# A change to a kernel

A Trainium2 kernel in Tile for eight cores. Each change is traced through the code before it is run; then its result is given, and at the end why.

## The inputs

From the reference program:

~~~python
kernel_name = 'mk_adaln_d1_jaxref_r4_a59ed6'
~~~

The reference program's inputs, by name, type and shape, before any split over the cores:

~~~text
L0_attn_x: bfloat16 [1, 2048, 1024]
L0_attn_A_log: bfloat16 [1024, 16]
L0_attn_D: bfloat16 [1024]
L0_attn_x_proj_w: bfloat16 [64, 1024]
L0_attn_dt_proj_w: bfloat16 [1024, 32]
L0_attn_dt_proj_b: bfloat16 [1024]
L0_ffn_gate_w: bfloat16 [2752, 1024]
L0_ffn_up_w: bfloat16 [2752, 1024]
L0_ffn_down_w: bfloat16 [1024, 2752]
L0_ffn_gate_a: bfloat16 [16, 1024]
L0_ffn_gate_b: bfloat16 [2752, 16]
L0_ffn_up_a: bfloat16 [16, 1024]
L0_ffn_up_b: bfloat16 [2752, 16]
L0_ffn_down_a: bfloat16 [16, 2752]
L0_ffn_down_b: bfloat16 [1024, 16]
L0_c: bfloat16 [1, 1024]
L0_wmod: bfloat16 [1024, 6144]
~~~

## The kernel

This version passes the check below.

~~~python
import concourse.bass as bass
import concourse.tile as tile
from concourse import mybir
from concourse.masks import make_identity
BF = mybir.dt.bfloat16
F32 = mybir.dt.float32
ALU = mybir.AluOpType
ACT = mybir.ActivationFunctionType
AX = mybir.AxisListType
GROUPS = [list(range(8))]
MESH = ("core_a", "core_b", "hbm")
D = 1024
NT = 2048
NS = 16
HO = 344
HS = [128, 128, 88]
EPS = 1e-5
CHUNKS = [512, 512, 512, 256, 256]
DVE_HC = (6, 7, 14, 15)
def input_shard_spec():
    return {
        "L0_attn_A_log": (MESH, None),
        "L0_attn_D": (MESH,),
        "L0_attn_dt_proj_w": (MESH, None),
        "L0_attn_dt_proj_b": (MESH,),
        "L0_ffn_gate_w": (MESH, None),
        "L0_ffn_up_w": (MESH, None),
        "L0_ffn_gate_b": (MESH, None),
        "L0_ffn_up_b": (MESH, None),
        "L0_ffn_down_w": (None, MESH),
        "L0_ffn_down_a": (None, MESH),
    }
def kernel(tc, ins, outs):
    nc = tc.nc
    pid = nc.partition_id()
    x = ins["L0_attn_x"]
    wmod = ins["L0_wmod"]
    out = outs[0]
    cst = tc.tile_pool(name="cst", bufs=1)
    scn = tc.tile_pool(name="scn", bufs=2)
    psp = tc.tile_pool(name="psp", bufs=1, space=bass.MemoryType.PSUM)
    with cst as cst, scn as scn, psp as psp:
        ident = cst.tile([128, 128], BF, name="ident")
        onec = cst.tile([128, 1], BF, name="onec")
        mhalf = cst.tile([128, 1], F32, name="mhalf")
        hn = cst.tile([128, NS, 512], BF, name="hn")
        hTo = cst.tile([128, NT], BF, name="hTo")
        xcol = cst.tile([128, 16, 128], BF, name="xcol")
        dt = cst.tile([128, NT], F32, name="dt")
        Aneg = cst.tile([128, NS], F32, name="Aneg")
        dtb = cst.tile([128, 1], F32, name="dtb")
        gao = cst.tile([128, 1], F32, name="gao")
        sbo = cst.tile([128, 1], F32, name="sbo")
        cbo = cst.tile([128, 1], F32, name="cbo")
        BT = cst.tile([128, 16, NS], BF, name="BT")
        dgD = cst.tile([128, 128], BF, name="dgD")
        Er = cst.tile([128, D], BF, name="Er")
        gT = cst.tile([128, 8, HO], BF, name="gT")
        uT = cst.tile([128, 8, HO], BF, name="uT")
        dT = cst.tile([128, 3, D], BF, name="dT")
        bc_dram = nc.dram_tensor("bc_dram", [16, 8, 256], BF)
        pro_cm = tc.tile_pool(name="pro", bufs=1)
        pro = pro_cm.__enter__()
        cT = pro.tile([128, 8], BF, name="cT")
        nc.sync.dma_start(out=cT[:], in_=ins["L0_c"][0, :].rearrange("(p k) -> p k", p=128))
        xn = pro.tile([128, 2, D], BF, name="xn")
        for a in range(2):
            nc.sync.dma_start(out=xn[:, a, :], in_=x[0, bass.ds(pid * 256 + 128 * a, 128), :])
        wm = pro.tile([128, 8, 256], BF, name="wm")
        nc.scalar.dma_start(out=wm[:], in_=wmod[:, bass.ds(pid * 256, 256)].rearrange("(p k) c -> p k c", p=128))
        wx = pro.tile([64, D], BF, name="wx")
        nc.sync.dma_start(out=wx[:], in_=ins["L0_attn_x_proj_w"][:, :])
        wg = pro.tile([128, 4, 8, 128], BF, name="wg")
        for j in range(1):
            nc.scalar.dma_start(out=wg[:, j], in_=wmod[:, bass.ds(pid * 128 + 2048 + 1024 * j, 128)].rearrange("(p k) c -> p k c", p=128))
        al = pro.tile([128, NS], BF, name="al")
        dd = pro.tile([128, 1], BF, name="dd")
        dw = pro.tile([128, 32], BF, name="dw")
        db_ = pro.tile([128, 1], BF, name="db_")
        nc.gpsimd.dma_start(out=dw[:], in_=ins["L0_attn_dt_proj_w"][:, :])
        nc.gpsimd.dma_start(out=db_[:], in_=ins["L0_attn_dt_proj_b"][:].rearrange("(p o) -> p o", o=1))
        nc.gpsimd.dma_start(out=al[:], in_=ins["L0_attn_A_log"][:, :])
        nc.gpsimd.dma_start(out=dd[:], in_=ins["L0_attn_D"][:].rearrange("(p o) -> p o", o=1))
        make_identity(nc, ident[:])
        nc.vector.memset(onec[:], 1.0 / 1024)
        nc.vector.memset(mhalf[:], -0.5)
        th = pro.tile([128, 8], F32, name="th")
        sc = pro.tile([128, 8], BF, name="sc")
        nc.scalar.activation(th[:], cT[:], ACT.Tanh, scale=0.5)
        nc.vector.tensor_scalar(th[:], th[:], 0.5, 0.5, ALU.mult, ALU.add)
        nc.vector.tensor_tensor(sc[:], th[:], cT[:], ALU.mult)
        mp = psp.tile([128, 2], F32, name="mp", tag="sm")
        for j in range(2):
            for k in range(8):
                nc.tensor.matmul(mp[:, j:j + 1], wm[:, k, 128 * j:128 * j + 128], sc[:, k:k + 1], start=(k == 0), stop=(k == 7))
        ms = pro.tile([128, 2], F32, name="ms")
        nc.vector.tensor_copy(ms[:], mp[:])
        mg = pro.tile([128, 8, 2], F32, name="mg")
        with tc.collective(replica_groups=GROUPS, shared_outs=[mg[:]], sems=1) as cc:
            inc = cc.remote_dma_broadcast_einops(mg[:], ms[:], remote_sem=cc.sems[0], repeat="R p f -> S p R f")
            cc.wait_inc(cc.sems[0], inc, acquire=[mg[:]])
        xh = pro.tile([128, 2, D], BF, name="xh")
        xhT = pro.tile([128, 8, 256], BF, name="xhT")
        for a in range(2):
            st = pro.tile([128, 2, 6], F32, name="st", tag="st", bufs=2)
            mv = pro.tile([128, 2], F32, name="mv", tag="mv", bufs=2)
            rs = pro.tile([128, 1], F32, name="rs", tag="rs", bufs=2)
            for q in range(2):
                nc.vector.bn_stats(st[:, q, :], xn[:, a, 512 * q:512 * q + 512])
            nc.vector.bn_aggr(mv[:], st[:])
            nc.vector.tensor_scalar(rs[:], mv[:, 1:2], EPS, None, ALU.add)
            nc.gpsimd.tensor_tensor(rs[:], rs[:], mhalf[:], ALU.pow)
            nc.vector.tensor_scalar(xh[:, a, :], xn[:, a, :], mv[:, 0:1], rs[:], ALU.subtract, ALU.mult)
        for k2 in range(4):
            hp = psp.tile([128, 2, 2, 128], BF, name="hp", tag="gu", bufs=3)
            for k in range(2):
                for a in range(2):
                    nc.tensor.transpose(hp[:, k, a, :], xh[:, a, 256 * k2 + 128 * k:256 * k2 + 128 * k + 128], ident[:])
            dst = xhT[:, 2 * k2:2 * k2 + 2, :]
            src = hp[:].rearrange("p k a t -> p k (a t)")
            if k2 % 2 == 0:
                nc.vector.tensor_copy(dst, src)
            else:
                nc.scalar.copy(dst, src)
        xhTo = pro.tile([128, 8, 256], BF, name="xhTo")
        with tc.collective(replica_groups=GROUPS, shared_outs=[xhTo[:]], sems=1, stream="a") as cc:
            inc = cc.remote_dma_broadcast_einops(xhTo[:], xhT[:], remote_sem=cc.sems[0], rearrange="R p S f -> S p R f")
            cc.wait_inc(cc.sems[0], inc, acquire=[xhTo[:]])
        wxT = pro.tile([128, 8, 64], BF, name="wxT")
        wxp = psp.tile([128, 8, 64], BF, name="wxp", tag="gu", bufs=3)
        for k in range(8):
            nc.tensor.transpose(wxp[:, k, :], wx[:, 128 * k:128 * k + 128], ident[0:64, 0:64])
        nc.scalar.copy(wxT[:], wxp[:])
        dwp = psp.tile([32, 128], BF, name="dwp", tag="gu", bufs=3)
        nc.tensor.transpose(dwp[:], dw[:], ident[:])
        dwT = pro.tile([32, 128], BF, name="dwT")
        nc.scalar.copy(dwT[:], dwp[:])
        nc.scalar.activation(Aneg[:], al[:], ACT.Exp)
        nc.gpsimd.tensor_scalar(Aneg[:], Aneg[:], -1.0, None, ALU.mult)
        nc.gpsimd.tensor_copy(dtb[:], db_[:])
        mall = mg[:].rearrange("p r j -> p (r j)")
        ca1 = pro.tile([128, 8], F32, name="ca1")
        sab = pro.tile([128, 8], BF, name="sab")
        nc.vector.tensor_scalar(ca1[:], mall[:, 8:16], 1.0, None, ALU.add)
        nc.vector.tensor_copy(sab[:], mall[:, 0:8])
        wxs = pro.tile([128, 8, 64], BF, name="wxs")
        nc.vector.tensor_tensor(wxs[:], wxT[:], ca1[:].rearrange("p k -> p k ()").to_broadcast([128, 8, 64]), ALU.mult)
        xb = psp.tile([64, 1], F32, name="xb", tag="sm")
        for k in range(8):
            nc.tensor.matmul(xb[:], wxT[:, k, :], sab[:, k:k + 1], start=(k == 0), stop=(k == 7))
        xbs = pro.tile([64, 1], F32, name="xbs")
        nc.vector.tensor_copy(xbs[:], xb[:])
        xpp = psp.tile([64, 256], F32, name="xpp", tag="gu", bufs=3)
        for k in range(8):
            nc.tensor.matmul(xpp[:], wxs[:, k, :], xhT[:, k, :], start=(k == 0), stop=(k == 7))
        xps = pro.tile([64, 256], BF, name="xps")
        nc.scalar.activation(xps[:], xpp[:], ACT.Identity, bias=xbs[:])
        xpd = pro.tile([48, 8, 256], BF, name="xpd")
        with tc.collective(replica_groups=GROUPS, shared_outs=[xpd[:], bc_dram[:]], sems=2, stream="b") as cc:
            inc = cc.remote_dma_broadcast_einops(xpd[:], xps[0:48, :], remote_sem=cc.sems[0], repeat="R p f -> S p R f")
            inc2 = cc.remote_dma_broadcast_einops(bc_dram[:], xps[48:64, :], remote_sem=cc.sems[1], repeat="R p f -> S p R f")
            cc.wait_inc(cc.sems[0], inc, acquire=[xpd[:]])
            cc.wait_inc(cc.sems[1], inc2, acquire=[bc_dram[:]])
        def clamp(dst, src, n, half):
            sg = pro.tile([128, 8], F32, name="sg", tag="sg", bufs=2)
            nc.vector.tensor_scalar(sg[:, :n], src, 0.0, None, ALU.is_ge)
            nc.vector.tensor_scalar(sg[:, :n], sg[:, :n], 2.0 * half, -1.0 * half, ALU.mult, ALU.add)
            ng = pro.tile([128, 8], F32, name="ng", tag="ng", bufs=2)
            nc.vector.tensor_scalar(ng[:, :n], src, -1.0, 0.25, ALU.mult, ALU.max)
            nc.vector.tensor_tensor(dst, src, ng[:, :n], ALU.max)
            nc.vector.tensor_tensor(dst, dst, sg[:, :n], ALU.mult)
        gp_ = psp.tile([128, 1], F32, name="gap", tag="sm")
        for k in range(8):
            nc.tensor.matmul(gp_[:], wg[:, 0, k, :], sc[:, k:k + 1], start=(k == 0), stop=(k == 7))
        gas = pro.tile([128, 1], F32, name="gas")
        nc.vector.tensor_copy(gas[:], gp_[:])
        clamp(gao[:], gas[:], 1, 1.0)
        gaD = pro.tile([128, 1], F32, name="gaD")
        nc.vector.tensor_tensor(gaD[:], gao[:], dd[:], ALU.mult)
        nc.vector.tensor_scalar(dgD[:], ident[:], gaD[:], None, ALU.mult)
        sao = pro.tile([128, 2], F32, name="sao")
        nc.vector.tensor_copy(sao[:, 0:1], mall[:, bass.ds(pid, 1)])
        nc.vector.tensor_scalar(sao[:, 1:2], mall[:, bass.ds(pid + 8, 1)], 1.0, None, ALU.add)
        xf = xhTo[:].rearrange("p r t -> p (r t)")
        for q in range(4):
            nc.vector.tensor_scalar(hTo[:, 512 * q:512 * q + 512], xf[:, 512 * q:512 * q + 512], sao[:, 1:2], sao[:, 0:1], ALU.mult, ALU.add)
        xd = xpd[:].rearrange("p r t -> p (r t)")
        for q in range(2):
            btp = psp.tile([128, 8, NS], BF, name="btp", tag="sm")
            for b in range(8):
                t_ = (8 * q + b) * 128
                nc.tensor.transpose(btp[:, b, :], xd[32:48, t_:t_ + 128], ident[32:48, 32:48])
            nc.vector.tensor_copy(BT[:, 8 * q:8 * q + 8, :], btp[:])
        for q in range(4):
            dp = psp.tile([128, 512], F32, name="dp", tag="gu", bufs=3)
            nc.tensor.matmul(dp[:], dwT[:], xd[0:32, 512 * q:512 * q + 512], start=True, stop=True)
            nc.scalar.activation(dt[:, 512 * q:512 * q + 512], dp[:], ACT.Softplus, bias=dtb[:])
        bcv = bc_dram[:].rearrange("k r t -> k (r t)")
        NCH = len(CHUNKS)
        T0 = [sum(CHUNKS[:c]) for c in range(NCH)]
        events = []
        state = {"ffn": None}
        def at(t, fn):
            events.append((t, len(events), fn))
        def run_until(t):
            while events:
                events.sort(key=lambda e: (e[0], e[1]))
                if events[0][0] > t:
                    return
                events.pop(0)[2]()
        us, uts, dgs, cts, ans, hcs, zs = {}, {}, {}, {}, {}, {}, {}
        def load_c(c, q):
            t0, T = T0[c], CHUNKS[c]
            ct = scn.tile([128, 4, 512], BF, name="Ct", tag="Ct", bufs=4)
            nc.sync.dma_start(out=ct[:, :, :T], in_=bcv[4 * q:4 * q + 4, t0:t0 + T].rearrange("n t -> () n t").to_broadcast([128, 4, T]))
            cts[c, q] = ct
        def make_u(c):
            t0, T = T0[c], CHUNKS[c]
            u = scn.tile([128, 512], BF, name="u", tag="u")
            nc.vector.scalar_tensor_tensor(u[:, :T], dt[:, t0:t0 + T], gao[:], hTo[:, t0:t0 + T], ALU.mult, ALU.mult)
            us[c] = u
        def make_ut(c):
            nb = CHUNKS[c] // 128
            utp = psp.tile([128, 4, 128], BF, name="utp", tag="sm")
            for b in range(nb):
                nc.tensor.transpose(utp[:, b, :], us[c][:, 128 * b:128 * b + 128], ident[:])
            ut = scn.tile([128, 4, 128], BF, name="ut", tag="ut")
            nc.scalar.copy(ut[:, :nb], utp[:, :nb])
            uts[c] = ut
        def make_dg(c, b):
            db = scn.tile([128, NS, 128], BF, name="db", tag="db", bufs=8)
            nc.gpsimd.affine_select(out=db[:], in_=BT[:, T0[c] // 128 + b, :].rearrange("p n -> p n ()").to_broadcast([128, NS, 128]), pattern=[[0, NS], [-1, 128]], base=0, channel_multiplier=1, compare_op=ALU.is_equal, fill=0.0)
            dgs[c, b] = db
        def exp_(c, n):
            t0, T = T0[c], CHUNKS[c]
            an = scn.tile([128, 512], F32, name="an", tag="an", bufs=5)
            nc.scalar.activation(an[:, :T], dt[:, t0:t0 + T], ACT.Exp, scale=Aneg[:, n:n + 1])
            ans[c, n] = an
        bps = {}
        def mul_b(c, n):
            nb = CHUNKS[c] // 128
            bp = psp.tile([128, 512], F32, name="bp", tag="b", bufs=3)
            for b in range(nb):
                nc.tensor.matmul(bp[:, 128 * b:128 * b + 128], uts[c][:, b, :], dgs[c, b][:, n, :], start=True, stop=True, skip_group_check=True)
            bps[c, n] = bp
        def scan_(c, n):
            T = CHUNKS[c]
            init = hn[:, n, CHUNKS[c - 1] - 1:CHUNKS[c - 1]] if c else 0.0
            nc.vector.tensor_tensor_scan(hn[:, n, :T], ans[c, n][:, :T], bps[c, n][:, :T], init, ALU.mult, ALU.add)
        def mul_c(c, n):
            T = CHUNKS[c]
            ct = cts[c, n // 4]
            if n in DVE_HC:
                if n % 2:
                    hc = scn.tile([128, 2, 512], BF, name="hcv", tag="hcv", bufs=2)
                    nc.vector.tensor_tensor(hc[:, :, :T], hn[:, n - 1:n + 1, :T], ct[:, n % 4 - 1:n % 4 + 1, :T], ALU.mult)
                    hcs[c, n - 1], hcs[c, n] = hc[:, 0, :T], hc[:, 1, :T]
            else:
                hc = scn.tile([128, 512], BF, name="hc", tag="hc", bufs=6)
                nc.gpsimd.tensor_tensor(hc[:, :T], hn[:, n, :T], ct[:, n % 4, :T], ALU.mult)
                hcs[c, n] = hc[:, :T]
        def sum_z(c, n):
            t0, T = T0[c], CHUNKS[c]
            nb = T // 128
            if n == 0:
                zs[c] = psp.tile([128, 512], F32, name="z", tag="z", bufs=1)
            z = zs[c]
            nc.tensor.matmul(z[:, :T], ident[:], hcs[c, n], start=(n == 0), stop=False, skip_group_check=True)
            if n == NS - 1:
                nc.tensor.matmul(z[:, :T], dgD[:], hTo[:, t0:t0 + T], start=False, stop=False, skip_group_check=True)
                for b in range(nb):
                    nc.tensor.matmul(z[:, 128 * b:128 * b + 128], xcol[:, t0 // 128 + b, :], ident[:], start=False, stop=(b == nb - 1), skip_group_check=True)
        def plan_ffn(c, now):
            ffn = state["ffn"]
            T = CHUNKS[c]
            t0 = T0[c]
            nb = T // 128
            f = T / 512
            z = zs[c]
            v = {}
            def stats():
                x1 = ffn.tile([128, 512], BF, name="x1", tag="x1", bufs=3)
                sq = ffn.tile([128, 512], BF, name="sq", tag="sq", bufs=1)
                nc.scalar.copy(x1[:, :T], z[:, :T])
                nc.scalar.activation(sq[:, :T], z[:, :T], ACT.Square)
                sp = psp.tile([128, 4, 2], F32, name="sp", tag="sm")
                for b in range(nb):
                    nc.tensor.matmul(sp[:, b, 0:1], x1[:, 128 * b:128 * b + 128], onec[:], start=True, stop=True, skip_group_check=True)
                    nc.tensor.matmul(sp[:, b, 1:2], sq[:, 128 * b:128 * b + 128], onec[:], start=True, stop=True, skip_group_check=True)
                v["x1"], v["sp"] = x1, sp
            def stats2():
                ss = ffn.tile([128, 4, 2], F32, name="ss", tag="ss", bufs=2)
                nc.vector.tensor_copy(ss[:, :nb], v["sp"][:, :nb])
                sg = ffn.tile([128, 64], F32, name="sg", tag="sg", bufs=2)
                sg = sg[:, :16 * nb].rearrange("p (r b f) -> p r b f", r=8, b=nb)
                with tc.collective(replica_groups=GROUPS, shared_outs=[sg], sems=1, stream="s") as cc:
                    inc = cc.remote_dma_broadcast_einops(sg, ss[:, :nb], remote_sem=cc.sems[0], repeat="R p b f -> S p R b f")
                    cc.wait_inc(cc.sems[0], inc, acquire=[sg])
                v["sg"] = sg
            def norm1():
                sr = ffn.tile([128, 4, 2], F32, name="sr", tag="sr", bufs=1)
                nc.vector.tensor_reduce(sr[:, :nb], v["sg"].rearrange("p r b f -> p b f r"), AX.X, ALU.add)
                m2 = ffn.tile([128, 4], F32, name="m2", tag="m2", bufs=1)
                nc.vector.tensor_tensor(m2[:, :nb], sr[:, :nb, 0], sr[:, :nb, 0], ALU.mult)
                rn = ffn.tile([128, 4], F32, name="rn", tag="rn", bufs=1)
                nc.vector.scalar_tensor_tensor(m2[:, :nb], sr[:, :nb, 1], EPS, m2[:, :nb], ALU.add, ALU.subtract)
                nc.gpsimd.tensor_tensor(rn[:, :nb], m2[:, :nb], mhalf[:].to_broadcast([128, nb]), ALU.pow)
                v["sr"], v["rn"] = sr, rn
            def norm2():
                sr, rn = v["sr"], v["rn"]
                rnb = ffn.tile([128, 2, 4], BF, name="rnb", tag="rnb", bufs=1)
                nc.vector.tensor_copy(rnb[:, 0, :nb], rn[:, :nb])
                nc.vector.scalar_tensor_tensor(rnb[:, 1, :nb], sr[:, :nb, 0], -1.0, rn[:, :nb], ALU.mult, ALU.mult)
                rb = psp.tile([128, 512], F32, name="rb", tag="gu", bufs=3)
                nb_ = psp.tile([128, 512], F32, name="nb", tag="gu", bufs=3)
                for j, ps in enumerate((rb, nb_)):
                    for b in range(nb):
                        nc.tensor.matmul(ps[:, 128 * b:128 * b + 128], rnb[:, j, b:b + 1].to_broadcast([128, 128]), ident[:], start=True, stop=True, skip_group_check=True)
                v["rb"], v["nb"] = rb, nb_
            def norm3():
                h2 = ffn.tile([128, 512], BF, name="h2", tag="h2", bufs=2)
                t1 = ffn.tile([128, 512], F32, name="t1", tag="t1", bufs=1)
                nc.vector.tensor_tensor(t1[:, :T], v["x1"][:, :T], v["rb"][:, :T], ALU.mult)
                nc.vector.tensor_tensor(t1[:, :T], t1[:, :T], v["nb"][:, :T], ALU.add)
                nc.scalar.activation(h2[:, :T], t1[:, :T], ACT.Identity, bias=sbo[:], scale=cbo[:])
                v["h2"] = h2
            def gather():
                ha = ffn.tile([128, 8 * 512], BF, name="ha", tag="ha", bufs=2)
                ha = ha[:, :8 * T].rearrange("p (r t) -> p r t", r=8)
                with tc.collective(replica_groups=GROUPS, shared_outs=[ha], sems=1, stream="h") as cc:
                    inc = cc.remote_dma_broadcast_einops(ha, v["h2"][:, :T], remote_sem=cc.sems[0], repeat="R p f -> S p R f")
                    cc.wait_inc(cc.sems[0], inc, acquire=[ha])
                v["ha"] = ha
                v["hid"] = ffn.tile([128, 3, 512], BF, name="hid", tag="hid", bufs=2)
            def mm(k3, W, key):
                m, c0 = HS[k3], 128 * k3
                ps = psp.tile([128, 512], F32, name="g" + key, tag="gu", bufs=3)
                for k in range(8):
                    nc.tensor.matmul(ps[:m, :T], W[:, k, c0:c0 + m], v["ha"][:, k, :], start=(k == 0), stop=(k == 7))
                v[key, k3] = ps
            def act_g(k3):
                m = HS[k3]
                tn = ffn.tile([128, 512], BF, name="tn", tag="tn", bufs=2)
                nc.scalar.activation(tn[:m, :T], v["g", k3][:m, :T], ACT.Tanh, scale=0.5)
                nc.vector.scalar_tensor_tensor(tn[:m, :T], tn[:m, :T], 1.0, v["g", k3][:m, :T], ALU.add, ALU.mult)
                v["t", k3] = tn
            def act_u(k3):
                m = HS[k3]
                uu = ffn.tile([128, 512], BF, name="uu", tag="uu", bufs=2)
                nc.scalar.copy(uu[:m, :T], v["u", k3][:m, :T])
                nc.vector.tensor_tensor(v["hid"][:m, k3, :T], v["t", k3][:m, :T], uu[:m, :T], ALU.mult)
            def down(b, hh):
                if b == 0 and hh == 0:
                    v["pt"] = ffn.tile([128, 4, D], BF, name="pt", tag="pt", bufs=2)
                dp = psp.tile([128, 512], F32, name="dpp", tag="gu", bufs=3)
                nc.tensor.matmul(dp[:], v["x1"][:, 128 * b:128 * b + 128], Er[:, 512 * hh:512 * hh + 512], start=True, stop=False)
                for k3 in range(3):
                    m = HS[k3]
                    nc.tensor.matmul(dp[:], v["hid"][:m, k3, 128 * b:128 * b + 128], dT[:m, k3, 512 * hh:512 * hh + 512], start=False, stop=(k3 == 2))
                v["d", b, hh] = dp
            def evac(b, hh):
                nc.scalar.copy(v["pt"][:, b, 512 * hh:512 * hh + 512], v["d", b, hh][:])
            def scatter():
                pt = v["pt"][:, :nb]
                ro = ffn.tile([16, 4, D], BF, name="ro", tag="ro", bufs=1)
                ro = ro[:, :nb]
                with tc.collective(replica_groups=GROUPS, shared_outs=[ro], shared_ins=[pt], sems=1, stream="r") as cc:
                    inc = cc.remote_dma_broadcast_einops(ro, pt, remote_sem=cc.sems[0], reduce="R (S i) b f -> S i b f", op=ALU.add)
                    cc.wait_inc(cc.sems[0], inc, acquire=[ro], acquire_for_writing=[pt])
                v["ro"] = ro
            def spread():
                og = ffn.tile([128, 4, D], BF, name="og", tag="og", bufs=1)
                og = og[:, :nb]
                with tc.collective(replica_groups=GROUPS, shared_outs=[og], sems=1, stream="o") as cc:
                    inc = cc.remote_dma_broadcast_einops(og, v["ro"], remote_sem=cc.sems[0], repeat="R i b f -> S (R i) b f")
                    cc.wait_inc(cc.sems[0], inc, acquire=[og])
                v["og"] = og
            def store():
                nc.sync.dma_start(out=out[0, t0:t0 + T, :].rearrange("(b p) d -> p b d", p=128), in_=v["og"])
            stats()
            at(now + 1.6, stats2)
            at(now + 5.0, norm1)
            at(now + 6.2, norm2)
            at(now + 7.2, norm3)
            at(now + 9.0, gather)
            t = max(now + 11.5 + 2.9 * f, state.get("pe", 0.0))
            q = 2.5 * f
            for k3 in range(3):
                at(t, lambda k3=k3: mm(k3, gT, "g"))
                at(t + q, lambda k3=k3: act_g(k3))
                at(t + q, lambda k3=k3: mm(k3, uT, "u"))
                at(t + 2 * q, lambda k3=k3: act_u(k3))
                t += 2 * q
            t += 1.2
            for b in range(nb):
                for hh in range(2):
                    at(t, lambda b=b, hh=hh: down(b, hh))
                    at(t + 1.3, lambda b=b, hh=hh: evac(b, hh))
                    t += 1.25
            state["pe"] = t
            t = max(t + 2.0, state.get("ro", 0.0))
            at(t, scatter)
            t += 2.5 + 5.8 * f
            t = max(t, state.get("og", 0.0))
            at(t, spread)
            state["ro"] = t + 0.1
            t += 2.0 + 2.9 * f
            at(t, store)
            state["og"] = t + 0.1
        p = {}
        def late_loads():
            p["raw"] = []
            p["la"] = []
            gub = p["gub"] = pro.tile([128, 2, 3, 16], BF, name="gub")
            for j, nm in enumerate(("gate", "up")):
                t = pro.tile([128, 3, D], BF, name="raw_" + nm)
                src = ins[f"L0_ffn_{nm}_w"]
                nc.sync.dma_start(out=t[:, 0:2], in_=src[0:256, :].rearrange("(k p) d -> p k d", p=128))
                nc.sync.dma_start(out=t[0:88, 2, :], in_=src[256:344, :])
                p["raw"].append(t)
                src = ins[f"L0_ffn_{nm}_b"]
                la = pro.tile([16, D], BF, name=f"la{j}")
                nc.sync.dma_start(out=gub[:, j, 0:2, :], in_=src[0:256, :].rearrange("(k p) r -> p k r", p=128))
                nc.sync.dma_start(out=gub[0:88, j, 2, :], in_=src[256:344, :])
                nc.sync.dma_start(out=la[:], in_=ins[f"L0_ffn_{nm}_a"][:, :])
                p["la"].append(la)
            for j in range(1, 4):
                nc.sync.dma_start(out=wg[:, j], in_=wmod[:, bass.ds(pid * 128 + 2048 + 1024 * j, 128)].rearrange("(p k) c -> p k c", p=128))
            rawd = p["rawd"] = pro.tile([128, 8, HO], BF, name="rawd")
            nc.sync.dma_start(out=rawd[:], in_=ins["L0_ffn_down_w"][:, :].rearrange("(k p) h -> p k h", p=128))
            lda = p["lda"] = pro.tile([16, HO], BF, name="lda")
            nc.sync.dma_start(out=lda[:], in_=ins["L0_ffn_down_a"][:, :])
            ldb = p["ldb"] = pro.tile([128, 8, 16], BF, name="ldb")
            nc.sync.dma_start(out=ldb[:], in_=ins["L0_ffn_down_b"][:, :].rearrange("(k p) r -> p k r", p=128))
            nc.sync.dma_start(out=xcol[:], in_=x[0, :, bass.ds(pid * 128, 128)].rearrange("(b p) d -> p b d", p=128))
        def lora_t():
            gbT = p["gbT"] = pro.tile([16, 2, HO], BF, name="gbT")
            bp = psp.tile([16, 2, 3, 128], BF, name="bpp", tag="sm")
            for j in range(2):
                for k in range(3):
                    m = HS[k]
                    nc.tensor.transpose(bp[:, j, k, :m], p["gub"][:m, j, k, :], ident[:m, :m])
            for j in range(2):
                nc.scalar.copy(gbT[:, j, :], bp[:, j].rearrange("p k t -> p (k t)")[:, :HO])
        def w_in(j, k):
            wp = psp.tile([128, 512], F32, name="wp", tag="gu", bufs=3)
            nc.tensor.matmul(wp[:, :HO], p["la"][j][:, 128 * k:128 * k + 128], p["gbT"][:, j, :], start=True, stop=False, skip_group_check=True)
            for h in range(3):
                m = HS[h]
                nc.tensor.matmul(wp[:, 128 * h:128 * h + m], p["raw"][j][:m, h, 128 * k:128 * k + 128], ident[:m, :m], start=False, stop=(h == 2), skip_group_check=True)
            p["w", j, k] = wp
        def w_in2(j, k):
            nc.scalar.copy((gT, uT)[j][:, k, :], p["w", j, k][:, :HO])
        def late_mod():
            lp = psp.tile([128, 3], F32, name="lp", tag="sm")
            for j in range(3):
                for k in range(8):
                    nc.tensor.matmul(lp[:, j:j + 1], wg[:, j + 1, k, :], sc[:, k:k + 1], start=(k == 0), stop=(k == 7))
            p["lp"] = lp
        def late_mod2():
            lms = pro.tile([128, 3], F32, name="lms")
            nc.vector.tensor_copy(lms[:], p["lp"][:])
            nc.vector.tensor_copy(sbo[:], lms[:, 0:1])
            nc.vector.tensor_scalar(cbo[:], lms[:, 1:2], 1.0, None, ALU.add)
            gbo = pro.tile([128, 1], F32, name="gbo")
            clamp(gbo[:], lms[:, 2:3], 1, 0.5)
            gba = p["gba"] = pro.tile([128, 8, 1], F32, name="gba")
            with tc.collective(replica_groups=GROUPS, shared_outs=[gba[:]], sems=1, stream="c") as cc:
                inc = cc.remote_dma_broadcast_einops(gba[:], gbo[:], remote_sem=cc.sems[0], repeat="R p f -> S p R f")
                cc.wait_inc(cc.sems[0], inc, acquire=[gba[:]])
        def late_mod3():
            dgb = p["dgb"] = pro.tile([128, 8, 128], BF, name="dgb")
            for k in range(8):
                nc.vector.tensor_scalar(dgb[:, k, :], ident[:], p["gba"][:, k, :], None, ALU.mult)
            dbT = p["dbT"] = pro.tile([16, 8, 128], BF, name="dbT")
            for q in range(2):
                dbp = psp.tile([16, 4, 128], F32, name="dbp", tag="gu", bufs=3)
                for k in range(4):
                    nc.tensor.matmul(dbp[:, k, :], p["ldb"][:, 4 * q + k, :], dgb[:, 4 * q + k, :], start=True, stop=True, skip_group_check=True)
                nc.scalar.copy(dbT[:, 4 * q:4 * q + 4, :], dbp[:])
        def w_out(h, q):
            m = HS[h]
            wp = psp.tile([128, 512], F32, name="wp2", tag="gu", bufs=3)
            nc.tensor.matmul(wp[:m, :], p["lda"][:, 128 * h:128 * h + m], p["dbT"][:, 4 * q:4 * q + 4, :].rearrange("p k t -> p (k t)"), start=True, stop=False, skip_group_check=True)
            for k in range(4):
                nc.tensor.matmul(wp[:m, 128 * k:128 * k + 128], p["rawd"][:, 4 * q + k, 128 * h:128 * h + m], p["dgb"][:, 4 * q + k, :], start=False, stop=(k == 3), skip_group_check=True)
            p["wd", h, q] = wp
        def w_out2(h, q):
            m = HS[h]
            nc.scalar.copy(dT[:m, h, 512 * q:512 * q + 512], p["wd", h, q][:m, :])
        def plan_prep():
            late_loads()
            at(12.0, lora_t)
            t = 12.6
            for j in range(2):
                for k in range(8):
                    at(t, lambda j=j, k=k: w_in(j, k))
                    at(t + 1.2, lambda j=j, k=k: w_in2(j, k))
                    t += 0.75
            at(18.0, late_mod)
            at(19.0, late_mod2)
            at(24.0, late_mod3)
            t = 25.5
            for h in range(3):
                for q in range(2):
                    at(t, lambda h=h, q=q: w_out(h, q))
                    at(t + 1.2, lambda h=h, q=q: w_out2(h, q))
                    t += 0.8
        with tc.manual_schedule():
            nc.gpsimd.memset(Er[:], 0.0)
            nc.gpsimd.tensor_copy(Er[:, bass.ds(pid * 128, 128)], ident[:])
            make_u(0)
            make_ut(0)
            for b in range(CHUNKS[0] // 128):
                make_dg(0, b)
            for q in range(4):
                load_c(0, q)
            plan_prep()
            steps = [(c, n) for c in range(NCH) for n in range(NS)]
            for g in range(3):
                exp_(*steps[g])
            mul_b(*steps[0])
            mul_b(*steps[1])
            LAG = 3
            now = 0.0
            zdone = 0
            def flush_z(upto):
                nonlocal zdone
                while zdone < upto:
                    c, n = steps[zdone]
                    sum_z(c, n)
                    zdone += 1
                    if n == NS - 1:
                        if state["ffn"] is None:
                            run_until(31.0)
                            pro_cm.__exit__(None, None, None)
                            ffn_cm = tc.tile_pool(name="ffn", bufs=1, reuse_waits="tile")
                            state["cm"], state["ffn"] = ffn_cm, ffn_cm.__enter__()
                        plan_ffn(c, now)
            for g, (c, n) in enumerate(steps):
                d = 1.6 * CHUNKS[c] / 512
                run_until(now)
                if c + 1 < NCH:
                    nbn = CHUNKS[c + 1] // 128
                    if n == 4:
                        make_u(c + 1)
                    if n == 6:
                        make_ut(c + 1)
                    if n in (3, 6, 9, 12) and (n - 3) // 3 < nbn:
                        make_dg(c + 1, (n - 3) // 3)
                    if n % 4 == 2:
                        load_c(c + 1, n // 4)
                if g + 3 < len(steps):
                    exp_(*steps[g + 3])
                tail = n in (0, 1) and c > 0
                flush_z(g + 1 - LAG if n >= LAG or c == 0 else (16 * c if n >= 1 else 16 * c - 2))
                scan_(c, n)
                if g + 2 < len(steps):
                    mul_b(*steps[g + 2])
                mul_c(c, n)
                now += d
            flush_z(len(steps))
            run_until(1e9)
            state["cm"].__exit__(None, None, None)
~~~

## The check

Each version is built for the chip and then run in the instruction-level simulator with its race detector on. The run must end, and the outputs must be finite and agree with the reference within bounds. A version can fail by a data race, a semaphore race, a deadlock, NaN or inf, wrong values, a read of memory that it has not written, or a refusal by the build. The simulator fills memory that was never written with NaN and refuses most reads of bytes that still belong to an earlier tile. Tile gives a tile its slot at its first write; tiles of one tag take their slots in the order in which the code first writes them, while other ready work may be reordered; a deadlock over slots is found when the kernel is built.

## Change 1, to the kernel above

~~~diff
--- before.py
+++ after.py
@@ -19,6 +19,7 @@
 DVE_HC = (6, 7, 14, 15)
 def input_shard_spec():
     return {
+        "L0_attn_x": (None, MESH, None),
         "L0_attn_A_log": (MESH, None),
         "L0_attn_D": (MESH,),
         "L0_attn_dt_proj_w": (MESH, None),
@@ -45,7 +46,7 @@
         mhalf = cst.tile([128, 1], F32, name="mhalf")
         hn = cst.tile([128, NS, 512], BF, name="hn")
         hTo = cst.tile([128, NT], BF, name="hTo")
-        xcol = cst.tile([128, 16, 128], BF, name="xcol")
+        xTo = cst.tile([128, 8, 256], BF, name="xTo")
         dt = cst.tile([128, NT], F32, name="dt")
         Aneg = cst.tile([128, NS], F32, name="Aneg")
         dtb = cst.tile([128, 1], F32, name="dtb")
@@ -54,33 +55,40 @@
         cbo = cst.tile([128, 1], F32, name="cbo")
         BT = cst.tile([128, 16, NS], BF, name="BT")
         dgD = cst.tile([128, 128], BF, name="dgD")
-        Er = cst.tile([128, D], BF, name="Er")
         gT = cst.tile([128, 8, HO], BF, name="gT")
         uT = cst.tile([128, 8, HO], BF, name="uT")
         dT = cst.tile([128, 3, D], BF, name="dT")
         bc_dram = nc.dram_tensor("bc_dram", [16, 8, 256], BF)
         pro_cm = tc.tile_pool(name="pro", bufs=1)
         pro = pro_cm.__enter__()
-        cT = pro.tile([128, 8], BF, name="cT")
-        nc.sync.dma_start(out=cT[:], in_=ins["L0_c"][0, :].rearrange("(p k) -> p k", p=128))
         xn = pro.tile([128, 2, D], BF, name="xn")
         for a in range(2):
-            nc.sync.dma_start(out=xn[:, a, :], in_=x[0, bass.ds(pid * 256 + 128 * a, 128), :])
+            nc.sync.dma_start(out=xn[:, a, :], in_=x[0, 128 * a:128 * a + 128, :])
+        cT = pro.tile([128, 8], BF, name="cT")
+        nc.scalar.dma_start(out=cT[:], in_=ins["L0_c"][0, :].rearrange("(p k) -> p k", p=128))
         wm = pro.tile([128, 8, 256], BF, name="wm")
         nc.scalar.dma_start(out=wm[:], in_=wmod[:, bass.ds(pid * 256, 256)].rearrange("(p k) c -> p k c", p=128))
         wx = pro.tile([64, D], BF, name="wx")
         nc.sync.dma_start(out=wx[:], in_=ins["L0_attn_x_proj_w"][:, :])
-        wg = pro.tile([128, 4, 8, 128], BF, name="wg")
-        for j in range(1):
-            nc.scalar.dma_start(out=wg[:, j], in_=wmod[:, bass.ds(pid * 128 + 2048 + 1024 * j, 128)].rearrange("(p k) c -> p k c", p=128))
         al = pro.tile([128, NS], BF, name="al")
         dd = pro.tile([128, 1], BF, name="dd")
         dw = pro.tile([128, 32], BF, name="dw")
         db_ = pro.tile([128, 1], BF, name="db_")
-        nc.gpsimd.dma_start(out=dw[:], in_=ins["L0_attn_dt_proj_w"][:, :])
-        nc.gpsimd.dma_start(out=db_[:], in_=ins["L0_attn_dt_proj_b"][:].rearrange("(p o) -> p o", o=1))
-        nc.gpsimd.dma_start(out=al[:], in_=ins["L0_attn_A_log"][:, :])
-        nc.gpsimd.dma_start(out=dd[:], in_=ins["L0_attn_D"][:].rearrange("(p o) -> p o", o=1))
+        nc.sync.dma_start(out=dw[:], in_=ins["L0_attn_dt_proj_w"][:, :])
+        nc.sync.dma_start(out=db_[:], in_=ins["L0_attn_dt_proj_b"][:].rearrange("(p o) -> p o", o=1))
+        nc.sync.dma_start(out=al[:], in_=ins["L0_attn_A_log"][:, :])
+        nc.sync.dma_start(out=dd[:], in_=ins["L0_attn_D"][:].rearrange("(p o) -> p o", o=1))
+        wg = pro.tile([128, 4, 8, 128], BF, name="wg")
+        nc.sync.dma_start(out=wg[:, 0], in_=wmod[:, bass.ds(pid * 128 + 2048, 128)].rearrange("(p k) c -> p k c", p=128))
+        p = {"raw": [], "la": []}
+        p["gub"] = pro.tile([128, 2, 3, 16], BF, name="gub")
+        for j, nm in enumerate(("gate", "up")):
+            src = ins[f"L0_ffn_{nm}_b"]
+            la = pro.tile([16, D], BF, name=f"la{j}")
+            nc.sync.dma_start(out=p["gub"][:, j, 0:2, :], in_=src[0:256, :].rearrange("(k p) r -> p k r", p=128))
+            nc.sync.dma_start(out=p["gub"][0:88, j, 2, :], in_=src[256:344, :])
+            nc.sync.dma_start(out=la[:], in_=ins[f"L0_ffn_{nm}_a"][:, :])
+            p["la"].append(la)
         make_identity(nc, ident[:])
         nc.vector.memset(onec[:], 1.0 / 1024)
         nc.vector.memset(mhalf[:], -0.5)
@@ -95,6 +103,14 @@
                 nc.tensor.matmul(mp[:, j:j + 1], wm[:, k, 128 * j:128 * j + 128], sc[:, k:k + 1], start=(k == 0), stop=(k == 7))
         ms = pro.tile([128, 2], F32, name="ms")
         nc.vector.tensor_copy(ms[:], mp[:])
+        for j, nm in enumerate(("gate", "up")):
+            t = pro.tile([128, 3, D], BF, name="raw_" + nm)
+            nc.gpsimd.tensor_copy(t[0:1, 0, 0:1], ms[0:1, 0:1])
+            nc.gpsimd.tensor_copy(t[0:1, 2, 0:1], ms[0:1, 0:1])
+            src = ins[f"L0_ffn_{nm}_w"]
+            nc.sync.dma_start(out=t[:, 0:2], in_=src[0:256, :].rearrange("(k p) d -> p k d", p=128))
+            nc.sync.dma_start(out=t[0:88, 2, :], in_=src[256:344, :])
+            p["raw"].append(t)
         mg = pro.tile([128, 8, 2], F32, name="mg")
         with tc.collective(replica_groups=GROUPS, shared_outs=[mg[:]], sems=1) as cc:
             inc = cc.remote_dma_broadcast_einops(mg[:], ms[:], remote_sem=cc.sems[0], repeat="R p f -> S p R f")
@@ -155,6 +171,8 @@
             nc.tensor.matmul(xpp[:], wxs[:, k, :], xhT[:, k, :], start=(k == 0), stop=(k == 7))
         xps = pro.tile([64, 256], BF, name="xps")
         nc.scalar.activation(xps[:], xpp[:], ACT.Identity, bias=xbs[:])
+        spw = pro.tile([128, 1], F32, name="spw")
+        nc.scalar.activation(spw[0:64, :], xps[:, 0:1], ACT.Softplus)
         xpd = pro.tile([48, 8, 256], BF, name="xpd")
         with tc.collective(replica_groups=GROUPS, shared_outs=[xpd[:], bc_dram[:]], sems=2, stream="b") as cc:
             inc = cc.remote_dma_broadcast_einops(xpd[:], xps[0:48, :], remote_sem=cc.sems[0], repeat="R p f -> S p R f")
@@ -191,10 +209,44 @@
                 t_ = (8 * q + b) * 128
                 nc.tensor.transpose(btp[:, b, :], xd[32:48, t_:t_ + 128], ident[32:48, 32:48])
             nc.vector.tensor_copy(BT[:, 8 * q:8 * q + 8, :], btp[:])
-        for q in range(4):
+        def softplus(q):
             dp = psp.tile([128, 512], F32, name="dp", tag="gu", bufs=3)
             nc.tensor.matmul(dp[:], dwT[:], xd[0:32, 512 * q:512 * q + 512], start=True, stop=True)
             nc.scalar.activation(dt[:, 512 * q:512 * q + 512], dp[:], ACT.Softplus, bias=dtb[:])
+        softplus(0)
+        xTp = pro.tile([128, 8, 256], BF, name="xTp")
+        for k2 in range(4):
+            hp = psp.tile([128, 2, 2, 128], BF, name="hp2", tag="gu", bufs=3)
+            for k in range(2):
+                for a in range(2):
+                    nc.tensor.transpose(hp[:, k, a, :], xn[:, a, 256 * k2 + 128 * k:256 * k2 + 128 * k + 128], ident[:])
+            nc.vector.tensor_copy(xTp[:, 2 * k2:2 * k2 + 2, :], hp[:].rearrange("p k a t -> p k (a t)"))
+        with tc.collective(replica_groups=GROUPS, shared_outs=[xTo[:]], sems=1, stream="a") as cc:
+            inc = cc.remote_dma_broadcast_einops(xTo[:], xTp[:], remote_sem=cc.sems[0], rearrange="R p S f -> S p R f")
+            cc.wait_inc(cc.sems[0], inc, acquire=[xTo[:]])
+        def lora_t():
+            gbT = p["gbT"] = pro.tile([16, 2, HO], BF, name="gbT")
+            bp = psp.tile([16, 2, 3, 128], BF, name="bpp", tag="sm")
+            for j in range(2):
+                for k in range(3):
+                    m = HS[k]
+                    nc.tensor.transpose(bp[:, j, k, :m], p["gub"][:m, j, k, :], ident[:m, :m])
+            for j in range(2):
+                nc.scalar.copy(gbT[:, j, :], bp[:, j].rearrange("p k t -> p (k t)")[:, :HO])
+        def w_in(j, k):
+            wp = psp.tile([128, 512], F32, name="wp", tag="gu", bufs=3)
+            nc.tensor.matmul(wp[:, :HO], p["la"][j][:, 128 * k:128 * k + 128], p["gbT"][:, j, :], start=True, stop=False, skip_group_check=True)
+            for h in range(3):
+                m = HS[h]
+                nc.tensor.matmul(wp[:, 128 * h:128 * h + m], p["raw"][j][:m, h, 128 * k:128 * k + 128], ident[:m, :m], start=False, stop=(h == 2), skip_group_check=True)
+            p["w", j, k] = wp
+        def w_in2(j, k):
+            (nc.vector.tensor_copy if k % 2 else nc.scalar.copy)((gT, uT)[j][:, k, :], p["w", j, k][:, :HO])
+        lora_t()
+        for j in range(2):
+            for k in range(8):
+                w_in(j, k)
+                w_in2(j, k)
         bcv = bc_dram[:].rearrange("k r t -> k (r t)")
         NCH = len(CHUNKS)
         T0 = [sum(CHUNKS[:c]) for c in range(NCH)]
@@ -228,6 +280,13 @@
             nc.scalar.copy(ut[:, :nb], utp[:, :nb])
             uts[c] = ut
         def make_dg(c, b):
+            if b == "all":
+                for b in range(CHUNKS[c] // 128):
+                    dgs[c, b] = scn.tile([128, NS, 128], BF, name="db", tag="db", bufs=8)
+                for q in range(4):
+                    for b in range(CHUNKS[c] // 128):
+                        nc.gpsimd.affine_select(out=dgs[c, b][:, 4 * q:4 * q + 4, :], in_=BT[:, T0[c] // 128 + b, 4 * q:4 * q + 4].rearrange("p n -> p n ()").to_broadcast([128, 4, 128]), pattern=[[0, 4], [-1, 128]], base=0, channel_multiplier=1, compare_op=ALU.is_equal, fill=0.0)
+                return
             db = scn.tile([128, NS, 128], BF, name="db", tag="db", bufs=8)
             nc.gpsimd.affine_select(out=db[:], in_=BT[:, T0[c] // 128 + b, :].rearrange("p n -> p n ()").to_broadcast([128, NS, 128]), pattern=[[0, NS], [-1, 128]], base=0, channel_multiplier=1, compare_op=ALU.is_equal, fill=0.0)
             dgs[c, b] = db
@@ -268,8 +327,7 @@
             nc.tensor.matmul(z[:, :T], ident[:], hcs[c, n], start=(n == 0), stop=False, skip_group_check=True)
             if n == NS - 1:
                 nc.tensor.matmul(z[:, :T], dgD[:], hTo[:, t0:t0 + T], start=False, stop=False, skip_group_check=True)
-                for b in range(nb):
-                    nc.tensor.matmul(z[:, 128 * b:128 * b + 128], xcol[:, t0 // 128 + b, :], ident[:], start=False, stop=(b == nb - 1), skip_group_check=True)
+                nc.tensor.matmul(z[:, :T], ident[:], xTo[:].rearrange("p r t -> p (r t)")[:, t0:t0 + T], start=False, stop=True, skip_group_check=True)
         def plan_ffn(c, now):
             ffn = state["ffn"]
             T = CHUNKS[c]
@@ -353,13 +411,18 @@
                 if b == 0 and hh == 0:
                     v["pt"] = ffn.tile([128, 4, D], BF, name="pt", tag="pt", bufs=2)
                 dp = psp.tile([128, 512], F32, name="dpp", tag="gu", bufs=3)
-                nc.tensor.matmul(dp[:], v["x1"][:, 128 * b:128 * b + 128], Er[:, 512 * hh:512 * hh + 512], start=True, stop=False)
                 for k3 in range(3):
                     m = HS[k3]
-                    nc.tensor.matmul(dp[:], v["hid"][:m, k3, 128 * b:128 * b + 128], dT[:m, k3, 512 * hh:512 * hh + 512], start=False, stop=(k3 == 2))
+                    nc.tensor.matmul(dp[:], v["hid"][:m, k3, 128 * b:128 * b + 128], dT[:m, k3, 512 * hh:512 * hh + 512], start=(k3 == 0), stop=(k3 == 2))
                 v["d", b, hh] = dp
             def evac(b, hh):
                 nc.scalar.copy(v["pt"][:, b, 512 * hh:512 * hh + 512], v["d", b, hh][:])
+            def resid():
+                xp_ = psp.tile([128, 4, 128], BF, name="xr", tag="gu", bufs=3)
+                for b in range(nb):
+                    nc.tensor.transpose(xp_[:, b, :], v["x1"][:, 128 * b:128 * b + 128], ident[:])
+                own = v["pt"][:, :nb, bass.ds(pid * 128, 128)]
+                nc.vector.tensor_tensor(own, own, xp_[:, :nb], ALU.add)
             def scatter():
                 pt = v["pt"][:, :nb]
                 ro = ffn.tile([16, 4, D], BF, name="ro", tag="ro", bufs=1)
@@ -384,7 +447,7 @@
             at(now + 7.2, norm3)
             at(now + 9.0, gather)
             t = max(now + 11.5 + 2.9 * f, state.get("pe", 0.0))
-            q = 2.5 * f
+            q = 2.9 * f
             for k3 in range(3):
                 at(t, lambda k3=k3: mm(k3, gT, "g"))
                 at(t + q, lambda k3=k3: act_g(k3))
@@ -395,9 +458,10 @@
             for b in range(nb):
                 for hh in range(2):
                     at(t, lambda b=b, hh=hh: down(b, hh))
-                    at(t + 1.3, lambda b=b, hh=hh: evac(b, hh))
-                    t += 1.25
+                    at(t + 1.2, lambda b=b, hh=hh: evac(b, hh))
+                    t += 1.1
             state["pe"] = t
+            at(t + 0.5, resid)
             t = max(t + 2.0, state.get("ro", 0.0))
             at(t, scatter)
             t += 2.5 + 5.8 * f
@@ -407,23 +471,7 @@
             t += 2.0 + 2.9 * f
             at(t, store)
             state["og"] = t + 0.1
-        p = {}
         def late_loads():
-            p["raw"] = []
-            p["la"] = []
-            gub = p["gub"] = pro.tile([128, 2, 3, 16], BF, name="gub")
-            for j, nm in enumerate(("gate", "up")):
-                t = pro.tile([128, 3, D], BF, name="raw_" + nm)
-                src = ins[f"L0_ffn_{nm}_w"]
-                nc.sync.dma_start(out=t[:, 0:2], in_=src[0:256, :].rearrange("(k p) d -> p k d", p=128))
-                nc.sync.dma_start(out=t[0:88, 2, :], in_=src[256:344, :])
-                p["raw"].append(t)
-                src = ins[f"L0_ffn_{nm}_b"]
-                la = pro.tile([16, D], BF, name=f"la{j}")
-                nc.sync.dma_start(out=gub[:, j, 0:2, :], in_=src[0:256, :].rearrange("(k p) r -> p k r", p=128))
-                nc.sync.dma_start(out=gub[0:88, j, 2, :], in_=src[256:344, :])
-                nc.sync.dma_start(out=la[:], in_=ins[f"L0_ffn_{nm}_a"][:, :])
-                p["la"].append(la)
             for j in range(1, 4):
                 nc.sync.dma_start(out=wg[:, j], in_=wmod[:, bass.ds(pid * 128 + 2048 + 1024 * j, 128)].rearrange("(p k) c -> p k c", p=128))
             rawd = p["rawd"] = pro.tile([128, 8, HO], BF, name="rawd")
@@ -432,25 +480,6 @@
             nc.sync.dma_start(out=lda[:], in_=ins["L0_ffn_down_a"][:, :])
             ldb = p["ldb"] = pro.tile([128, 8, 16], BF, name="ldb")
             nc.sync.dma_start(out=ldb[:], in_=ins["L0_ffn_down_b"][:, :].rearrange("(k p) r -> p k r", p=128))
-            nc.sync.dma_start(out=xcol[:], in_=x[0, :, bass.ds(pid * 128, 128)].rearrange("(b p) d -> p b d", p=128))
-        def lora_t():
-            gbT = p["gbT"] = pro.tile([16, 2, HO], BF, name="gbT")
-            bp = psp.tile([16, 2, 3, 128], BF, name="bpp", tag="sm")
-            for j in range(2):
-                for k in range(3):
-                    m = HS[k]
-                    nc.tensor.transpose(bp[:, j, k, :m], p["gub"][:m, j, k, :], ident[:m, :m])
-            for j in range(2):
-                nc.scalar.copy(gbT[:, j, :], bp[:, j].rearrange("p k t -> p (k t)")[:, :HO])
-        def w_in(j, k):
-            wp = psp.tile([128, 512], F32, name="wp", tag="gu", bufs=3)
-            nc.tensor.matmul(wp[:, :HO], p["la"][j][:, 128 * k:128 * k + 128], p["gbT"][:, j, :], start=True, stop=False, skip_group_check=True)
-            for h in range(3):
-                m = HS[h]
-                nc.tensor.matmul(wp[:, 128 * h:128 * h + m], p["raw"][j][:m, h, 128 * k:128 * k + 128], ident[:m, :m], start=False, stop=(h == 2), skip_group_check=True)
-            p["w", j, k] = wp
-        def w_in2(j, k):
-            nc.scalar.copy((gT, uT)[j][:, k, :], p["w", j, k][:, :HO])
         def late_mod():
             lp = psp.tile([128, 3], F32, name="lp", tag="sm")
             for j in range(3):
@@ -490,29 +519,21 @@
             nc.scalar.copy(dT[:m, h, 512 * q:512 * q + 512], p["wd", h, q][:m, :])
         def plan_prep():
             late_loads()
-            at(12.0, lora_t)
-            t = 12.6
-            for j in range(2):
-                for k in range(8):
-                    at(t, lambda j=j, k=k: w_in(j, k))
-                    at(t + 1.2, lambda j=j, k=k: w_in2(j, k))
-                    t += 0.75
-            at(18.0, late_mod)
-            at(19.0, late_mod2)
-            at(24.0, late_mod3)
-            t = 25.5
+            for q in range(1, 4):
+                at(7.0, lambda q=q: softplus(q))
+            at(12.0, late_mod)
+            at(12.5, late_mod2)
+            at(16.5, late_mod3)
+            t = 17.5
             for h in range(3):
                 for q in range(2):
                     at(t, lambda h=h, q=q: w_out(h, q))
                     at(t + 1.2, lambda h=h, q=q: w_out2(h, q))
                     t += 0.8
         with tc.manual_schedule():
-            nc.gpsimd.memset(Er[:], 0.0)
-            nc.gpsimd.tensor_copy(Er[:, bass.ds(pid * 128, 128)], ident[:])
             make_u(0)
             make_ut(0)
-            for b in range(CHUNKS[0] // 128):
-                make_dg(0, b)
+            make_dg(0, "all")
             for q in range(4):
                 load_c(0, q)
             plan_prep()
@@ -532,13 +553,13 @@
                     zdone += 1
                     if n == NS - 1:
                         if state["ffn"] is None:
-                            run_until(31.0)
+                            run_until(23.0)
                             pro_cm.__exit__(None, None, None)
                             ffn_cm = tc.tile_pool(name="ffn", bufs=1, reuse_waits="tile")
                             state["cm"], state["ffn"] = ffn_cm, ffn_cm.__enter__()
                         plan_ffn(c, now)
             for g, (c, n) in enumerate(steps):
-                d = 1.6 * CHUNKS[c] / 512
+                d = (1.25 if c == 0 else 1.75) * CHUNKS[c] / 512
                 run_until(now)
                 if c + 1 < NCH:
                     nbn = CHUNKS[c + 1] // 128
~~~

### Trace

1. Hunks, in order.
 - `input_shard_spec`: `L0_attn_x` is sharded on tokens.
 - `xcol` becomes `xTo` [128,8,256] BF; `Er` goes.
 - Loads: `xn` takes local rows; `cT` moves to the scalar queue, the small weights to sync; `gub`, `la` and `wg[:, 0]` load early.
 - `raw_gate`/`raw_up` are allocated early, with two one-element gpsimd writes before their DMAs.
 - `spw`: a Softplus on `xps`.
 - `softplus(q)` becomes a function; only `softplus(0)` runs in the prologue. `xTp` transposes (tag `gu`), a collective into `xTo` (stream "a"), and `lora_t`/`w_in`/`w_in2` also move there.
 - `make_dg(0,"all")` writes four `db` tiles by quarters.
 - `sum_z` uses `xTo`; `down` loses the `Er` matmul; `resid` is added; event times change.
 - `late_loads` and `plan_prep` shrink; `softplus(1..3)` are events at 7.0.
 - `run_until(31.0)` becomes 23.0; `d` becomes 1.25 for c=0 and 1.75 later.

2. Sharded `x`: each core holds [1,256,1024]. `x[0, 128 * a:128 * a + 128, :]` for a=0,1 covers rows 0..255. The other full read, `xcol`, is deleted, so no access runs past the shard.

3. Do the gpsimd writes to `t[0:1, 0, 0:1]` corrupt the weights? The later DMAs into `t[:, 0:2]` and `t[0:88, 2, :]` overwrite both elements. The accesses overlap, so Tile orders write after write. `w_in` reads `[:m, h]` with m=128,128,88, all covered by the DMAs.

4. `spw[0:64]` is a ScalarE write with SBUF input [64,1]; nothing reads it. `xps` is written one line earlier. It is legal.

5. `xTp`: for k2=0..3 each `hp2` is 2·2·128·2 = 1024 bytes, inside one bank. The copies fill planes 0..7. The broadcast `R p S f -> S p R f` sends plane S to core S, giving [p, rank, token], the same form as `xhTo`. Flattened, column t0 is token t0, so `xTo[...][:, t0:t0 + T]` matches `z`. `ident.T @ xT` yields channels on partitions, which is what the transposing `xcol` matmul gave. Stop is now on a single matmul over T ≤ 512 columns.

6. `w_in`, j=0,k=0: `la`, `gbT` and `raw` are all written earlier. The first matmul starts over 344 columns; the three identity matmuls add 128+128+88. At each `w_in` its `w_in2` follows, so three `gu` slots turn over. j=1,k=7 is the same, evacuated by VectorE. `gT` and `uT` are fully written.

7. `make_dg(0,"all")`: four tiles are first written in order b=0..3 at q=0; q=1..3 fill n=4..15. `mul_b(0,n)` reads `dgs[0,b][:, n, :]`, already issued. Eight slots hold these four plus the next chunk's four.

8. Space: cst holds hn 16384, hTo 4096, xTo 4096, dt 8192, gT/uT 11008, dT 6144 and about 1.3 KB more, near 51 KB. scn is 73728 bytes. pro is near 71 KB with `xTp`. The total is about 196 KB (191 KiB) against roughly 208 KiB usable. PSUM tags are sm 1, gu 3, b 3, z 1 = 8 banks.

9. Who writes `dt` before each read? Formerly the loop wrote all four quarters in the prologue. Now `softplus(0)` writes `dt[:, 0:512]` only, and `at(7.0, lambda q=q: softplus(q))` writes the rest. The main loop does `now += d` with d = 1.25·512/512 = 1.25 for c=0.
 - g=0: now=0; `run_until(0.0)` fires nothing.
 - g=3: now=3.75.
 - g=4: now=5.0; `run_until(5.0)` meets `events[0][0]` = 7.0 > 5.0 and returns. Then `if n == 4: make_u(c + 1)` runs `make_u(1)`.
 - g=5: now=6.25, nothing fires.
 - g=6: now=7.5; only here are `softplus(1..3)` issued.

10. `make_u(1)` has t0=512, T=512 and reads `dt[:, 512:1024]` in `scalar_tensor_tensor(u[:, :T], dt[:, t0:t0 + T], gao[:], hTo[...])`. Could a dependency make it wait for softplus(1)? Tile derives dependencies from accesses already traced; the later write becomes a write after this read, which keeps it behind the read. The section is also under `manual_schedule`. Is there another writer of those bytes? `dt` is in `cst`, bufs=1, and the only writes are in `softplus`. So columns 512..1023 are unwritten at the read, on every schedule.

11. Consequence: the read takes the NaN fill, `us[1]` is NaN, `make_ut(1)` at n=6 transposes it, and `mul_b` spreads it into the scan inputs of chunk 1. `exp_(1,0)` is issued at g=13, after softplus(1), so only `make_u(1)` is early. `make_u(2)` comes in chunk 1 and is safe.

12. Remaining places. The last `w_out2` is at 17.5+4.0+1.2 = 22.7 ≤ 23.0, so `pro` closes after it. `resid` at t+0.5 follows the last `evac` at t+0.1 and precedes `scatter` at t+2.0 or later; it has one PSUM input and one SBUF input, as the Trainium skill's limit of one PSUM tensor input for VectorE asks. `down` starts at k3=0 and writes all 128 partitions.

13. One certain fault stands: the read of `dt[:, 512:1024]` before its write. Nothing else found precedes it. The forecast is a failure by reading never-written memory, which would appear as NaN if it were noticed only by value.

Verdict before the run: it reads memory that it has not written, or goes out of bounds (chance of passing: 4 in 100).

### Result

The version read memory that it had not written, or went out of bounds.

~~~text
concourse.bass_interp.WorkerFailure: Worker process crashed during simulation: 1 (exit code 1), 2 (exit code 1), 3 (exit code 1), 4 (exit code 1), 5 (exit code 1), 6 (exit code 1), 7 (exit code 1), 8 (exit code 1)
Worker 1 raised RuntimeError: Attempt to read data for sbuf tensor dt_116 (id: 12) accessed memory that's uninitialized
(The other workers' errors are in this exception's `raised`, and on stderr.)
~~~

## Trying a fix

Steps 9 to 11 found this fault: `dt_116` in the message is the tile `dt`, and workers 1 to 8 all stop on it. Columns 512 to 1023 are read by `make_u(1)` at 5.0, before the events at 7.0 that write them.

~~~diff
--- before.py
+++ after.py
@@ -521,5 +521,5 @@
             late_loads()
             for q in range(1, 4):
-                at(7.0, lambda q=q: softplus(q))
+                at(3.0, lambda q=q: softplus(q))
             at(12.0, late_mod)
             at(12.5, late_mod2)
~~~

At g=3, with `now` at 3.75, all three quarters of `dt` are written, one step before `make_u(1)` reads the second; `exp_(1,0)` and later readers follow too. Each `dp` is evacuated at once, and no other `gu` tile is live then, so no slot pressure or space is added. The remaining risk is a second fault hidden behind the first, in the `ffn` events, the reused `pro` bytes or `resid`. Chance of passing: 80 in 100.

The patched version passed the check.

The run confirms that `dt` is written before every read the simulator made; the patched version was not run on a chip. The patch cures the fault and gives up only three steps of the deferral, g=3 instead of g=6. "workers 1 to 8 all stop on it" goes beyond the message: it prints an error for worker 1 alone and exit codes for the rest. The other hunks passed together, none alone.

## Why change 1 failed

The deciding rule is how Tile tracks accesses: a dependency reaches back only to accesses already traced, so a write traced later waits behind the read instead of feeding it. Before the change, the prologue loop traced all four writes of `dt` ahead of the main loop, so no clock value mattered. The late event broke that order. A chip would be harmed too: `u` for chunk 1 would be computed from whatever those bytes held (not run).

The trace in hindsight. The forecast was right. Step 9 decided it by running `now` to 5.0 at g=4 and 7.5 at g=6; step 10 showed that no other line writes those columns. Step 11 is false in "the read takes the NaN fill, `us[1]` is NaN": the simulator refused the read itself, so no transpose or scan of chunk 1 received a NaN from it. The recounts hold: 73728 bytes for `scn`, about 71 KB for `pro`, 22.7 for the last `w_out2`, and g=13 for `exp_(1,0)`. The patched version differs only in the event time, so it settles the doubts about space, `xTo`, `resid`, the quartered `make_dg` and the early weight loads, in the simulator only. No second fault showed.

To carry over. When prologue writes become timed events, run the loop clock by hand to the first reader of each slice and check that the event fires before that reader is traced, since a write traced after its read cannot feed it.
